# A change to a kernel

A Trainium2 kernel in raw Bass. Each change is traced through the code before it is run; then its result is given, and at the end why.

## The inputs

From the reference program:

~~~python
kernel_name = 'mk_sandwich_d1_jaxref_r2_9c4913'
~~~

The reference program's inputs, by name, type and shape:

~~~text
L0_attn_x: float32 [4, 2048, 512]
L0_attn_Wq: float32 [512, 512]
L0_attn_Wk: float32 [512, 512]
L0_attn_Wv: float32 [512, 512]
L0_attn_Wg: float32 [512, 512]
L0_attn_Wb: float32 [512, 512]
L0_attn_Wa: float32 [16, 512]
L0_attn_dt_bias: float32 [16]
L0_attn_A_log: float32 [16]
L0_attn_norm_w: float32 [32]
L0_attn_Wo: float32 [512, 512]
L0_attn_bo: float32 [512]
L0_ffn_col_emb: float32 [16, 512]
L0_ffn_gate_w1: float32 [512, 256]
L0_ffn_gate_b1: float32 [256]
L0_ffn_gate_w2: float32 [256, 16]
L0_ffn_gate_b2: float32 [16]
L0_ffn_W_cols: float32 [16, 512, 128]
L0_ffn_b_cols: float32 [16, 128]
L0_ffn_proj_w: float32 [2048, 512]
L0_ffn_proj_b: float32 [512]
L0_ffn_ln_g: float32 [512]
L0_ffn_ln_b: float32 [512]
~~~

## The kernel

This version passes the check below. Parts that the changes do not touch are left out, as marked.

~~~python
import math
from contextlib import ExitStack
import concourse.bass as bass
from concourse import mybir
F32 = mybir.dt.float32
I32 = mybir.dt.int32
U32 = mybir.dt.uint32
ALU = mybir.AluOpType
ACT = mybir.ActivationFunctionType
AX = mybir.AxisListType
B, L, D = 4, 2048, 512
H, DH = 16, 32
P = 128
KD = D // P
HP = P // DH
T = 64
NT = L // T
BL = P // T
TB = B // BL
BT = B * T
C = DH
NC = T // C
CS = C // 2
G = KD * B
NP = 5
E, N = 16, 128
HID = 256
ROWS = B * L
XSW = D + 4
SHARE = ROWS + 2 * P
PADROW = E // 2 * SHARE
MQ = 4
NM = -(-(ROWS // P + E - 1) // MQ) * MQ
RSQRT_GUESS = float(0x5f3759df)
NEG = -1.0e30
WID = [CS - 1 - s for s in range(CS - 1)]
# ... lines 37 to 40 left out
GU = G // 2
NW = 3
TURNS = [("pair", 0, 1, i) for i in range(len(PACKS))] + [
    ("xT", 0), ("xT", 1), ("qk", 0), ("rms", 0), ("alpha",), ("qk", 1), ("rms", 1), ("ss", 0)] + [
    ("pair", 1, 0, i) for i in range(len(PACKS))] + [
    ("wo", 0), ("wo", 1), ("qk", 2), ("ss", 1), ("G", 0), ("G", 1), ("qk", 3)] + [
    ("pair", 1, 1, i) for i in range(len(PACKS))] + [
    ("ss", 2), ("gate", 0), ("ss", 3), ("gate", 1), ("beta", 0), ("xfT", 0), ("xfT", 1), ("beta", 1), ("hid",)] + [
    ("pair", 0, 0, i) for i in range(len(PACKS))] + [
    ("v", 0), ("logits",), ("v", 1), ("rank",)]
BANK = {use: n % NW for n, use in enumerate(TURNS)}
class Chain:
    def __init__(self, eng, sem):
        self.eng, self.sem, self.n = eng, sem, 0
    def __call__(self, ins, behind=0):
        self.n += 1
        ins.then_inc(self.sem, 1)
        self.eng.wait_ge(self.sem, self.n - behind)
    def restart(self):
        self.eng.sem_inc(self.sem, -self.n)
        self.n = 0
def sandwich_kernel(nc, x, w_in, wa, dt_bias, a_log, norm_w, wo, bo, col_emb, gw1, gb1, gw2, gb2,
                    w_cols, b_cols, proj_w, proj_b, ln_g, ln_b,
                    c_sq, c_sel, c_mask, c_iota, c_pad, c_tok, c_row, c_col, out, xs_dram):
    with ExitStack() as ctx:
        def sb(name, shape, dt=F32):
            return ctx.enter_context(nc.sbuf_tensor(name, shape, dt))
        def ps(name, shape):
            return ctx.enter_context(nc.psum_tensor(name, shape, F32))
        def sem(name):
            return ctx.enter_context(nc.semaphore(name))
        squares = sb("squares", [P, 5, P])
        ident, blk1, ucum, ustrict, ones = (squares[:, i, :] for i in range(5))
# ... lines 74 to 76 left out
        w_sb = sb("w_sb", [P, KD, NP * D])
        wa_sb = sb("wa_sb", [P, KD, H])
        dtb = sb("dtb", [P, H])
        neg_a = sb("neg_a", [P, H])
        nw = sb("nw", [P, 1])
        wo_sb = sb("wo_sb", [P, KD, D])
        bo_sb = sb("bo_sb", [P, D])
        gw1_sb = sb("gw1_sb", [P, KD, HID])
        gb1_sb = sb("gb1_sb", [P, HID // P])
        gw2_sb = sb("gw2_sb", [P, HID // P, E])
        gb2_sb = sb("gb2_sb", [P, E])
        ceT = sb("ceT", [P, KD, E])
# ... lines 89 to 94 stand in the diff
        stats = sb("stats", [P, TB, 6])
        mv = sb("mv", [P, TB, 2])
        ve = sb("ve", [P, TB])
        rstd = sb("rstd", [P, TB])
        nt1 = sb("nt1", [P, TB])
        nmr = sb("nmr", [P, TB])
        x_rstd = sb("x_rstd", [P, TB])
        x_nmr = sb("x_nmr", [P, TB])
        alog = sb("alog", [P, 4, TB * H])
        la = sb("la", [P, TB, H])
# ... lines 105 to 109 left out
        qr = [sb(f"qr{n}", [P, GU * T]) for n in range(2)]
# ... lines 111 to 115 left out
        A = [sb(f"A{c}", [P, G, 2, C]) for c in range(NC)]
# ... lines 117 to 126 left out
        y = sb("y", [P, TB, D])
        x1 = sb("x1", [P, TB, D])
# ... lines 129 to 135 left out
        slot = sb("slot", [P, TB], I32)
# ... lines 137 to 142 left out
        xfT = xn[:].rearrange("p b d -> p (b d)").rearrange("p (k t) -> p k t", k=KD)
# ... lines 144 to 152 left out
        def side_by_side(flat, at, n, width):
            return [flat[:, at + i * width:at + (i + 1) * width] for i in range(n)]
        wc = [a.rearrange("p (k n) -> p k n", k=KD) for a in side_by_side(w_flat, 0, MQ, D)]
        pw = side_by_side(w_flat, MQ * D, MQ, D)
        pb_sb, lg_sb, lb_sb = side_by_side(w_flat, 2 * MQ * D, 3, D)
        xs = side_by_side(w_flat, (2 * MQ + 3) * D, MQ, XSW)
        pad = w_flat[:, (2 * MQ + 3) * D + MQ * XSW:(2 * MQ + 3) * D + (MQ + 1) * XSW]
        xsb = [a[:, n * D:(n + 1) * D] for a in (vT_flat, beta_flat) for n in range(2)]
        ya = [a[:, n * D:(n + 1) * D] for a in (eg_flat, dec_flat) for n in range(2)]
        z = side_by_side(sel_flat, 0, MQ, D)
# ... lines 163 to 179 stand in the diff
        uq = ps("uq", [P, G, C])
        su = ps("su", [P, G, DH])
        kkq_flat = kkq[:].rearrange("p g a t -> p (g a t)")
        m_tp = [w[:] for w in work[0:2]]
        m_hp = [a[:].rearrange("p g t -> p (g t)")[:, 0:P] for a in (uk, uq)]
        m_yp = [kkq_flat[:, n * D:(n + 1) * D] for n in range(2)]
        loaded = sem("loaded")
        dve_step, act_step, pool_step = sem("dve_step"), sem("act_step"), sem("pool_step")
        names = """x_loaded xt_free xres_loaded x1_free x1_ready store_done
            x_norm_ready norm_ready xn_ready xT_full xT_ready alpha_full la_e_ready la_l_ready la_ready lax_ready
            G_full g_copied gT_ready diff_ready dec_ready eg_ready
            qk_full q_sq_ready ss_full q_r_ready qraw_free kq_free kq_ready_pe kq_ready_p
            v_full beta_full gate_full vb_ready beta_ready vb_free gate_ready sg_free
            pair_full pr_copied pr_ready pairs_free kkq_full kkq_free A_ready kt_ready kd_ready kqd_ready
            uk_full uq_free corr_full delT_ready S_ready S_ready_p su_full Sd_ready o_full
            o_sq_ready rms_full o_r_ready ctx_raw o_copied ctx_ready wo_full zn_ready y_ready
# ... lines 196 to 202 stand in the diff
        work_free = [sem(f"work{i}_free") for i in range(NW)]
        def bank(*use):
            return work[BANK[use]][:]
        def bank_free(*use):
            return work_free[BANK[use]]
        def unit(a, hp):
            return a[:, hp * GU:(hp + 1) * GU]
        def flat(a):
            return a.rearrange("p g t -> p (g t)")
        def per_chunk(a):
            return a.rearrange("p (g c t) -> p g c t", g=GU, c=NC)
        block = ctx.enter_context(nc.Block())
# ... lines 215 to 217 left out
        loads = [
            (squares[:], c_sq), (sel[:], c_sel), (mask[:], c_mask), (iota[:], c_iota), (tok0[:], c_tok), (krow[:], c_row), (col[:], c_col),
# ... lines 220 to 230 left out
        def _(sp):
            for dst, src in loads:
                sp.dma_start(dst, src).then_inc(loaded, 16)
            def load_tokens(i):
                sp.wait_ge(s["xt_free"], 1)
                sp.sem_inc(s["xt_free"], -1)
                for bl in range(BL):
                    sp.dma_start(xt[bl * T:(bl + 1) * T], x_v[bl, bass.ds(i, 1)].rearrange("i t b d -> (i t) b d"))\
                        .then_inc(s["x_loaded"], 16)
            def add_and_store(i):
                sp.wait_ge(s["x1_free"], 1)
                sp.sem_inc(s["x1_free"], -1)
                for bl in range(BL):
                    sp.dma_start(x1[bl * T:(bl + 1) * T], x_v[bl, bass.ds(i, 1)].rearrange("i t b d -> (i t) b d"))\
                        .then_inc(s["xres_loaded"], 16)
                sp.wait_ge(s["x1_ready"], 1)
                sp.sem_inc(s["x1_ready"], -1)
                for bl in range(BL):
                    sp.dma_start(out_v[bl, bass.ds(i, 1)].rearrange("i t b d -> (i t) b d"), x1[bl * T:(bl + 1) * T])\
                        .then_inc(s["store_done"], 16)
                sp.wait_ge(s["store_done"], 16 * BL)
                sp.sem_inc(s["store_done"], -(16 * BL))
            load_tokens(0)
            load_tokens(1)
            with sp.Fori(0, NT - 2) as i:
# ... lines 256 to 260 left out
            sp.wait_ge(s["table_ready"], 1)
            sp.sem_inc(s["table_ready"], -1)
            for dst, src in ((pad, c_pad), (pb_sb, proj_b.partition_broadcast(P)), (lg_sb, ln_g.partition_broadcast(P)),
                             (lb_sb, ln_b.partition_broadcast(P))):
                sp.dma_start(dst, src).then_inc(s["m_pad"], 16)
            sp.wait_ge(s["m_pad"], 64)
            sp.sem_inc(s["m_pad"], -64)
            for e in range(E):
                behind = nc.sync.value_load(cnt[0:1, e:e + 1], min_val=0, max_val=PADROW)
                sp.dma_start(xs_dram[bass.ds(behind, P)], pad).then_inc(s["m_pad"], 16)
            sp.dma_start(xs_dram[PADROW:PADROW + P], pad).then_inc(s["m_pad"], 16)
            sp.wait_ge(s["m_pad"], 16 * (E + 1))
            sp.sem_inc(s["m_pad"], -(16 * (E + 1)))
            sp.wait_ge(s["scat_done"], 16 * TB * NT)
            with sp.Fori(0, NM // MQ) as q:
                for u in range(MQ):
                    e_m = nc.sync.value_load(tab[0:1, 0, bass.ds(q * MQ + u, 1)], min_val=0, max_val=E - 1)
# ... lines 278 to 283 stand in the diff
                    sp.dma_start(wc[u], w_cols[bass.ds(e_m, 1)].rearrange("e (k p) n -> p (e k) n", p=P))\
                        .then_inc(m_wc[u], 16)
                    sp.dma_start(bc[:, u:u + 1], b_cols[bass.ds(e_m, 1)].rearrange("e n o -> (e n) o"))\
                        .then_inc(m_wc[u], 16)
                    sp.dma_start(pw[u], proj_w[bass.ds(e_m, 1)].rearrange("e n d -> (e n) d")).then_inc(m_wc[u], 16)
        @block.tensor
        def _(pe):
            def into(*use):
                pe.wait_ge(bank_free(*use), 1)
                pe.sem_inc(bank_free(*use), -1)
                return bank(*use)
            def project(name, j, hp, half):
# ... lines 296 to 298 left out
                for f in range(KD):
                    mm = pe.matmul(w[:, half * BT:(half + 1) * BT], w_sb[:, f, j * D + hg * P:j * D + (hg + 1) * P],
                                   xT[:, f, :], start=(f == 0), stop=(f == KD - 1))
                if half:
                    mm.then_inc(s[name + "_full"], 1)
# ... lines 304 to 308 left out
            def turn(name, src, n):
                w = into(name, n)
                for half in range(2):
                    f = 2 * n + half
                    for tb in range(TB):
                        mm = pe.transpose(w[:, half * BT + tb * P:half * BT + (tb + 1) * P], src[:, tb, f * P:(f + 1) * P], ident)
                mm.then_inc(s[name + "_full"], 1)
            def on_tiles(half, full, product):
                for g in range(half * GU, (half + 1) * GU):
                    for h in range(HP):
                        mm = product(g, slice(DH * h, DH * h + DH), slice(DH * h, DH * h + CS))
                if half and full:
                    mm.then_inc(s[full], 1)
# ... lines 322 to 327 left out
            def spread_pairs(c, j, i):
                w = into("pair", c, j, i)
                o = 0
                for t0 in PACKS[i]:
                    n = G * WID[t0]
                    mm = pe.matmul(w[:, o:o + n], sel[:, j * CS + t0, :], A[c][:, :, 0, j * CS + t0 + 1:(j + 1) * CS],
                                   start=(o == 0), stop=True, skip_group_check=True)
                    o += n
                mm.then_inc(s["pair_full"], 1)
# ... lines 337 to 368 left out
            def log_alpha(tb):
                w = bank("alpha") if tb else into("alpha")
                for f in range(KD):
                    mm = pe.matmul(w[:, tb * H:(tb + 1) * H], xT[:, f, tb * P:(tb + 1) * P], wa_sb[:, f, :],
                                   start=(f == 0), stop=(f == KD - 1))
                if tb == TB - 1:
                    mm.then_inc(s["alpha_full"], 1)
            def decays(hp):
                w = into("G", hp)
                for half in range(2):
                    hg = 2 * hp + half
                    for tb in range(TB):
                        mm = pe.matmul(w[:, half * BT + tb * P:half * BT + (tb + 1) * P],
                                       lax[:, tb, hg * HP:(hg + 1) * HP, :].rearrange("p h e -> p (h e)"), ucum,
                                       start=True, stop=True)
                mm.then_inc(s["G_full"], 1)
# ... lines 385 to 389 left out
            def output_projection(tb):
                w = into("wo", tb)
                for hg in range(KD):
                    mm = pe.matmul(w, flat(ctxT[:, hg * B + tb * BL:hg * B + (tb + 1) * BL, :]), wo_sb[:, hg, :],
                                   start=(hg == 0), stop=(hg == KD - 1))
                mm.then_inc(s["wo_full"], 1)
            def gate_hidden():
                w = into("hid")
                for n in range(HID // P):
                    for f in range(KD):
                        mm = pe.matmul(w[:, n * BT:(n + 1) * BT], gw1_sb[:, f, n * P:(n + 1) * P], xfT[:, f, :],
                                       start=(f == 0), stop=(f == KD - 1))
                mm.then_inc(s["hid_full"], 1)
            def gate_logits(tb):
# ... lines 404 to 407 left out
                tok = slice(tb * P, (tb + 1) * P)
                for f in range(KD):
                    pe.matmul(w[:, tb * 2 * E:tb * 2 * E + E], xfT[:, f, tok], ceT[:, f, :],
                              start=(f == 0), stop=(f == KD - 1))
                for n in range(HID // P):
                    mm = pe.matmul(w[:, tb * 2 * E + E:(tb + 1) * 2 * E], hT[:, n, tok], gw2_sb[:, n, :],
                                   start=(n == 0), stop=(n == HID // P - 1))
                if tb == TB - 1:
                    mm.then_inc(s["logits_full"], 1)
            def ranks():
# ... lines 418 to 425 left out
                for tb in range(TB):
                    mm = pe.matmul(w[:, TB * E:(TB + 1) * E], ones, oh[:, tb, :], start=False, stop=(tb == TB - 1),
                                   skip_group_check=True)
                mm.then_inc(s["rank_full"], 1)
# ... lines 430 to 574 left out
            pe.wait_ge(loaded, ALL)
            pe.wait_ge(s["ce_n"], 1)
            pe.sem_inc(s["ce_n"], -1)
            for k in range(KD):
                mm = pe.transpose(work[0][:, k * E:(k + 1) * E], ce[:, k * P:(k + 1) * P], ident[0:E, 0:E])
            mm.then_inc(s["ce_T"], 1)
            step(1, False, False, True)
            step(0, True, False, True)
            with pe.Fori(0, NT // 2 - 1):
                step(1, True, True, True)
                step(0, True, True, True)
# ... lines 586 to 619 stand in the diff
            def load_ln_exp():
                nc.scalar.preload_act_table_set("natural_log_exp_and_others")
            def norm_tokens(dst, src, r, nm, ready):
                for tb in range(TB):
                    link(nc.scalar.activation(dst[:, tb, 0:D], src[:, tb, :], ACT.Identity,
                                              scale=r[:, tb:tb + 1], bias=nm[:, tb:tb + 1]))
                    act.sem_inc(ready, 1)
            def copy_pairs(c, j):
                act.wait_ge(s["pairs_free"], 1)
                act.sem_inc(s["pairs_free"], -1)
                for i, pack in enumerate(PACKS):
# ... lines 631 to 633 left out
                    link(nc.scalar.activation(pairs[j][:, OFF[pack[0]]:OFF[pack[0]] + n], bank("pair", c, j, i)[:, 0:n], ACT.Copy))
                    act.sem_inc(bank_free("pair", c, j, i), 1)
                act.sem_inc(s["pr_copied"], 1)
            def copy_outputs(c):
                act.wait_ge(s["o_full"], 1)
                act.sem_inc(s["o_full"], -1)
                link(nc.scalar.activation(oT[:, :, c * C:(c + 1) * C], uq[:], ACT.Copy))
                act.sem_inc(s["uq_free"], 1)
            def copy_turned(name, dst, ready, n):
                act.wait_ge(s[name + "_full"], 1)
                act.sem_inc(s[name + "_full"], -1)
                link(nc.scalar.activation(dst[:, 2 * n:2 * n + 2, :].rearrange("p k t -> p (k t)"), bank(name, n), ACT.Copy))
                act.sem_inc(bank_free(name, n), 1)
                act.sem_inc(ready, 1)
            def copy_and_square(n):
# ... lines 649 to 652 left out
                link(nc.scalar.activation(qraw[n % 2][:], bank("qk", n), ACT.Copy))
# ... lines 654 to 656 left out
            def inverse_norm(n):
                r = qr[n % 2][:]
# ... lines 659 to 662 left out
                nc.scalar.activation(r, r, ACT.Exp, scale=-0.5, **({"bias": lnq[:]} if n < 2 else {}))\
                    .then_inc(s["q_r_ready"], 1)
            def copy_decays(hp, p_next):
# ... lines 666 to 668 left out
                link(nc.scalar.activation(gsb[hp], w, ACT.Copy))
# ... lines 670 to 681 left out
            def inverse_rms(hp):
                r = qr[hp][:]
                act.wait_ge(s["rms_full"], 1)
                act.sem_inc(s["rms_full"], -1)
                link(nc.scalar.activation(r, bank("rms", hp), ACT.Ln, scale=1.0 / DH, bias=eps6[:]))
# ... lines 687 to 692 left out
            def copy_values(hp):
                act.wait_ge(s["v_full"], 1)
                act.sem_inc(s["v_full"], -1)
                link(nc.scalar.activation(flat(unit(vT, hp)), bank("v", hp), ACT.Copy))
                act.sem_inc(bank_free("v", hp), 1)
            def step(p, chain, after, ahead):
# ... lines 699 to 716 left out
                if ahead:
# ... lines 718 to 720 left out
                    nc.scalar.activation(alog[:, 3, :], alog[:, 2, :], ACT.Ln, bias=1.0).then_inc(s["la_l_ready"], 1)
# ... lines 722 to 756 left out
                if after:
# ... lines 758 to 761 left out
                    for tb in range(TB):
                        link(nc.scalar.activation(junk[:, tb, :], xfw[:, tb, 0:D], ACT.Square, accum_out=ssq[:, tb:tb + 1]))
# ... lines 764 to 780 left out
                if after:
                    act.wait_ge(s["hid_full"], 1)
                    act.sem_inc(s["hid_full"], -1)
                    for n in range(HID // P):
                        link(nc.scalar.activation(hT[:, n, :], bank("hid")[:, n * BT:(n + 1) * BT], ACT.Gelu, bias=gb1_sb[:, n:n + 1]))
# ... lines 786 to 807 left out
            link(nc.scalar.activation(neg_a[:], neg_a[:], ACT.Exp))
            act.sem_inc(s["setup_a"], 1)
            link(nc.scalar.activation(junk[0:E, 0, :], ce, ACT.Square, accum_out=ce_s[:, 0:1]))
            act.sem_inc(s["ce_sq"], 1)
            link.restart()
            step(1, False, False, True)
            step(0, True, False, True)
            with act.Fori(0, NT // 2 - 1):
                step(1, True, True, True)
                step(0, True, True, True)
# ... lines 818 to 837 stand in the diff
            link = Chain(pool, pool_step)
            def decay_state(p, c):
                pool.wait_ge(s["S_ready_p"], 1)
                pool.sem_inc(s["S_ready_p"], -1)
                nc.gpsimd.tensor_tensor(Sd[:], S[:], eg_end[p][:, :, c:c + 1].to_broadcast([P, G, DH]), ALU.mult)\
                    .then_inc(s["Sd_ready"], 1)
            def decay_k_and_q(c):
                link(nc.gpsimd.tensor_tensor(kqd[c][:], kq[:, :, c], eg[:, :, c * C:(c + 1) * C].unsqueeze(2).to_broadcast([P, G, 2, C]),
                                             ALU.mult))
                pool.sem_inc(s["kqd_ready"], 1)
            def pairs_times_beta(c, j):
                pool.wait_ge(s["pr_copied"], 1)
                pool.sem_inc(s["pr_copied"], -1)
                for t0 in range(CS - 1):
                    a = pairs[j][:, OFF[t0]:OFF[t0] + G * WID[t0]].rearrange("p (g t) -> p g t", g=G)
                    t = c * C + j * CS + t0 + 1
                    ins = nc.gpsimd.tensor_tensor(a, a, beta[:, :, t:t + WID[t0]], ALU.mult)
                ins.then_inc(s["pr_ready"], 1)
            def step(p, chain, after, ahead, added):
                if chain:
# ... lines 858 to 863 left out
                    for c in range(NC):
                        link(nc.gpsimd.tensor_tensor(kd[c][:], kd[c][:], dec[:, :, c * C + C - 1:c * C + C].to_broadcast([P, G, C]),
                                                     ALU.mult))
                        pool.sem_inc(s["kd_ready"], 1)
                if ahead:
                    pool.wait_ge(s["la_ready"], 1)
                    pool.sem_inc(s["la_ready"], -1)
                    nc.gpsimd.tensor_copy(lax, la[:].unsqueeze(3).to_broadcast([P, TB, H, DH])).then_inc(s["lax_ready"], 1)
                if after:
                    for hp in range(2):
                        pool.wait_ge(s["o_copied"], 1)
                        pool.sem_inc(s["o_copied"], -1)
                        nc.gpsimd.tensor_tensor(unit(ctxT, hp), unit(ctxT, hp), unit(silu[1 - p], hp), ALU.mult)\
# ... lines 877 to 879 left out
                if after:
                    pool.wait_ge(s["xres_loaded"], 16 * BL)
                    pool.sem_inc(s["xres_loaded"], -(16 * BL))
                    for tb in range(TB):
                        pool.wait_ge(s["zn_ready"], 1)
                        pool.sem_inc(s["zn_ready"], -1)
                        link(nc.gpsimd.tensor_tensor(x1[:, tb, :], x1[:, tb, :], y[:, tb, :], ALU.add))
                    pool.sem_inc(s["y_ready"], 1)
                    pool.sem_inc(s["x1_ready"], 1)
                if ahead:
                    for hp in range(2):
# ... lines 891 to 893 left out
                        link(nc.gpsimd.tensor_tensor(d, gsb[hp], gT[hp], ALU.subtract))
                        dt = d.rearrange("p (n t) -> p n t", t=C)
                        link(nc.gpsimd.tensor_tensor(dt, dt, mask[:].unsqueeze(1).to_broadcast([P, GU * NC, C]), ALU.add))
# ... lines 897 to 906 left out
                    pool.wait_ge(s["beta_ready"], 2)
                    pool.sem_inc(s["beta_ready"], -2)
                    pairs_times_beta(0, 0)
                if after:
                    pool.wait_ge(s["slot_ready"], 1)
                    pool.sem_inc(s["slot_ready"], -1)
                    for tb in range(TB):
                        nc.gpsimd.indirect_dma_start(
                            xs_dram, bass.IndirectOffsetOnAxis(ap=slot[:, tb:tb + 1].bitcast(U32), axis=0),
                            xfw[:, tb, :], None).then_inc(s["scat_done"], 16)
# ... lines 917 to 922 stand in the diff
            pool.sem_inc(s["base_ready"], 1)
            for n in ("xt_free", "x1_free", "kkq_free", "uq_free", "sg_free", "S_ready_p"):
                pool.sem_inc(s[n], 1)
            for f in work_free:
                pool.sem_inc(f, 1)
            for n in ("pairs_free", "qraw_free"):
                pool.sem_inc(s[n], 2)
            link.restart()
            ROW = 16 * TB
            step(1, False, False, True, None)
            step(0, True, False, True, None)
            with pool.Fori(0, NT // 2 - 1) as i:
                step(1, True, True, True, i * (2 * ROW) + ROW)
                step(0, True, True, True, i * (2 * ROW) + 2 * ROW)
            step(1, True, True, False, (NT - 1) * ROW)
            step(0, False, True, False, NT * ROW)
# ... lines 939 to 968 stand in the diff
            link = Chain(dve, dve_step)
            v = nc.vector
            turns = (slice(0, G // 2), slice(G // 2, G))
            def rsqrt(r, var, t):
                link(v.tensor_scalar(r.bitcast(I32), var.bitcast(I32), -0.5, RSQRT_GUESS, ALU.mult, ALU.add))
                for _ in range(3):
                    link(v.tensor_tensor(t, r, r, ALU.mult))
                    link(v.scalar_tensor_tensor(t, t, -0.5, var, ALU.mult, ALU.mult))
                    link(v.scalar_tensor_tensor(r, t, 1.5, r, ALU.add, ALU.mult))
            def token_stats(src, tb):
                link(v.bn_stats(stats[:, tb, :], src[:, tb, :]))
                link(v.bn_aggr(mv[:, tb, :], stats[:, tb, :]))
            def token_norm(r, nm, ready):
                link(v.tensor_scalar(ve[:], mv[:, :, 1], 1e-5, None, ALU.add))
                rsqrt(r[:], ve[:], nt1[:])
                link(v.scalar_tensor_tensor(nm[:], mv[:, :, 0], -1.0, r[:], ALU.mult, ALU.mult))
# ... lines 985 to 991 left out
            def decay_products(c):
                dve.wait_ge(s["kkq_full"], 1)
                dve.sem_inc(s["kkq_full"], -1)
                link(v.tensor_tensor(A[c][:], kkq[:], dec[:, :, c * C:(c + 1) * C].unsqueeze(2).to_broadcast([P, G, 2, C]), ALU.mult))
                dve.sem_inc(s["kkq_free"], 1)
                dve.sem_inc(s["A_ready"], 1)
            def solve_half(c, j):
                h = slice(j * CS, (j + 1) * CS)
                th = slice(c * C + j * CS, c * C + (j + 1) * CS)
                for g in turns:
                    link(v.tensor_tensor(Ut[:, g], vT[:, g, th], uk[:, g, h], ALU.subtract), behind=1)
                for g in turns:
                    link(v.tensor_tensor(U[:, g, h], Ut[:, g], beta[:, g, th], ALU.mult), behind=1)
# ... lines 1005 to 1009 left out
                for t0 in range(CS - 1):
                    n, at = WID[t0], j * CS + t0
                    pr = pairs[j][:, OFF[t0]:OFF[t0] + G * n].rearrange("p (g t) -> p g t", g=G)
                    for g in turns:
                        link(v.tensor_tensor(Ut[:, g, 0:n], pr[:, g], U[:, g, at:at + 1].to_broadcast([P, G // 2, n]),
                                             ALU.mult), behind=1)
                    for g in turns:
                        link(v.tensor_tensor(U[:, g, at + 1:at + 1 + n], U[:, g, at + 1:at + 1 + n], Ut[:, g, 0:n],
                                             ALU.subtract), behind=1)
# ... lines 1019 to 1022 left out
            def add_to_state():
# ... lines 1024 to 1027 left out
                link(v.tensor_tensor(S[:], Sd[:], su[:], ALU.add))
                dve.sem_inc(s["S_ready"], 1)
                dve.sem_inc(s["S_ready_p"], 1)
            def scale(n):
# ... lines 1032 to 1034 left out
                link(v.tensor_tensor(unit(kq, hp)[:, :, :, 1 - j, :], per_chunk(qraw[n % 2][:]), per_chunk(qr[n % 2][:]), ALU.mult))
# ... lines 1036 to 1038 left out
            def alpha_argument():
                dve.wait_ge(s["alpha_full"], 1)
                dve.sem_inc(s["alpha_full"], -1)
                link(v.tensor_tensor(alog[:, 0, :].rearrange("p (b h) -> p b h", b=TB),
                                     bank("alpha")[:, 0:TB * H].rearrange("p (b h) -> p b h", b=TB),
                                     dtb[:].unsqueeze(1).to_broadcast([P, TB, H]), ALU.add))
                dve.sem_inc(bank_free("alpha"), 1)
                link(v.scalar_tensor_tensor(alog[:, 1, :], alog[:, 0, :], -1.0, alog[:, 0, :], ALU.mult, ALU.max))
                dve.sem_inc(s["la_e_ready"], 1)
            def log_alpha():
                dve.wait_ge(s["la_l_ready"], 1)
                dve.sem_inc(s["la_l_ready"], -1)
                link(v.scalar_tensor_tensor(alog[:, 1, :], alog[:, 0, :], 0.0, alog[:, 3, :], ALU.max, ALU.add))
                link(v.tensor_tensor(la[:], alog[:, 1, :].rearrange("p (b h) -> p b h", b=TB),
                                     neg_a[:].unsqueeze(1).to_broadcast([P, TB, H]), ALU.mult))
                dve.sem_inc(s["la_ready"], 1)
            def normed_outputs(hp):
                dve.wait_ge(s["o_r_ready"], 1)
                dve.sem_inc(s["o_r_ready"], -1)
                link(v.scalar_tensor_tensor(flat(unit(ctxT, hp)), flat(unit(oT, hp)), nw[:], qr[hp][:], ALU.mult, ALU.mult))
                dve.sem_inc(s["ctx_raw"], 1)
                dve.sem_inc(s["o_copied"], 1)
            def choose_columns():
# ... lines 1062 to 1064 left out
                link(v.tensor_tensor(lt[:, 1], lw[:, :, 1, :], gb2_sb[:].unsqueeze(1).to_broadcast([P, TB, E]), ALU.add))
                dve.sem_inc(s["lg_ready"], 1)
                link(v.tensor_tensor(lt[:, 0], lw[:, :, 0, :], rstd[:].unsqueeze(2).to_broadcast([P, TB, E]), ALU.mult))
# ... lines 1068 to 1070 left out
                link(v.tensor_scalar(lt[:, 1], lt[:, 1], 0.5, 0.5, ALU.mult, ALU.add))
                link(v.tensor_tensor(lt[:, 0], lt[:, 0], lt[:, 1], ALU.add))
                link(v.tensor_reduce(l1[:, 0, :], lt[:, 0], AX.X, ALU.max))
                link(v.tensor_tensor(lt[:, 2], lt[:, 0], l1[:, 0, :].unsqueeze(2).to_broadcast([P, TB, E]), ALU.subtract))
                dve.sem_inc(s["d_ready"], 1)
                link(v.tensor_scalar(lt[:, 4], lt[:, 2], 0.0, -float(E), ALU.is_ge, ALU.mult))
                link(v.tensor_tensor(lt[:, 4], lt[:, 4], iota[:].unsqueeze(1).to_broadcast([P, TB, E]), ALU.add))
                link(v.tensor_reduce(l1[:, 1, :], lt[:, 4], AX.X, ALU.min))
                link(v.tensor_tensor(oh[:], lt[:, 4], l1[:, 1, :].unsqueeze(2).to_broadcast([P, TB, E]), ALU.is_equal))
# ... lines 1080 to 1082 left out
                link(v.tensor_reduce(l1[:, 2, :], lt[:, 3], AX.X, ALU.add))
                link(v.reciprocal(xfw[:, :, D], l1[:, 2, :]))
                link(v.tensor_copy(xfw[:, :, D + 1], tokf[:]))
                link(v.tensor_scalar(tokf[:], tokf[:], float(T), None, ALU.add))
                link(v.memset(xfw[:, :, D + 2:XSW], 0.0))
            def rows_of_tokens():
# ... lines 1089 to 1091 left out
                link(v.tensor_tensor(lt[:, 5], w[:, 0:TB * E].rearrange("p (b e) -> p b e", b=TB),
                                     base[:].unsqueeze(1).to_broadcast([P, TB, E]), ALU.add))
                link(v.tensor_tensor(base[:], base[:], w[:, TB * E:(TB + 1) * E], ALU.add))
                dve.sem_inc(bank_free("rank"), 1)
                link(v.tensor_tensor(lt[:, 5], lt[:, 5], col[:, 1, :].unsqueeze(1).to_broadcast([P, TB, E]), ALU.mult))
                link(v.tensor_tensor(lt[:, 5], lt[:, 5], col[:, 0, :].unsqueeze(1).to_broadcast([P, TB, E]), ALU.add))
                link(v.tensor_tensor(lt[:, 5], lt[:, 5], oh[:], ALU.mult))
                link(v.tensor_reduce(slotf[:], lt[:, 5], AX.X, ALU.add))
                link(v.tensor_copy(slot[:], slotf[:]))
                dve.sem_inc(s["slot_ready"], 1)
            def step(p, chain, after, ahead):
# ... lines 1103 to 1128 left out
                if after:
                    for tb in range(TB):
                        dve.wait_ge(s["wo_full"], 1)
                        dve.sem_inc(s["wo_full"], -1)
                        link(v.tensor_tensor(y[:, tb, :], bank("wo", tb), bo_sb[:], ALU.add))
# ... lines 1134 to 1156 left out
                if ahead:
                    scale(2)
                    scale(3)
                    for hp in range(2):
                        dve.wait_ge(s["gate_ready"], 1)
                        dve.sem_inc(s["gate_ready"], -1)
                        link(v.tensor_tensor(flat(unit(silu[1 - p], hp)), bank("gate", hp), sg[:], ALU.mult))
# ... lines 1164 to 1174 left out
                if after:
# ... lines 1176 to 1178 left out
                    rsqrt(rstd[:], ve[:], nt1[:])
# ... lines 1180 to 1187 left out
            link(v.memset(lnq[:], -0.5 * math.log(DH)))
# ... lines 1189 to 1191 left out
            link(v.tensor_scalar(neg_a[:], neg_a[:], -1.0, None, ALU.mult))
# ... lines 1193 to 1195 left out
            rsqrt(ce_s[:, 2:3], ce_s[:, 1:2], ce_s[:, 3:4])
            link(v.tensor_scalar(ce, ce, ce_s[:, 2:3], None, ALU.mult))
# ... lines 1198 to 1200 left out
            link(v.tensor_copy(ceT[:].rearrange("p k e -> p (k e)"), work[0][:, 0:KD * E]))
            dve.wait_ge(s["base_ready"], 1)
            dve.sem_inc(s["base_ready"], -1)
            link(v.tensor_copy(tokf[:], tok0[:]))
            next_tokens_norm()
            link.restart()
            step(1, False, False, True)
            step(0, True, False, True)
            with dve.Fori(0, NT // 2 - 1):
                step(1, True, True, True)
                step(0, True, True, True)
# ... lines 1212 to 1218 stand in the diff
            link(v.tensor_reduce(tb[:, 0, :], tb2[:], AX.X, ALU.add))
            link(v.tensor_copy(tb[:, 1, :], tb[:, 0, :]))
            for e in range(1, E):
                link(v.tensor_tensor(tb[:, 1, e:e + 1], tb[:, 1, e:e + 1], tb[:, 1, e - 1:e], ALU.add))
            link(v.tensor_tensor(tb2[:], tb[:, 1, :].unsqueeze(2).to_broadcast([P, E, P]),
                                 krow[:].unsqueeze(1).to_broadcast([P, E, P]), ALU.is_le))
            link(v.tensor_reduce(tabf[:, 1, :], tb2[:].rearrange("p e m -> p m e"), AX.X, ALU.add))
            for n, step in ((2, tb[:, 0, :]), (3, col[:, 3, :]), (4, col[:, 4, :])):
                link(v.tensor_tensor(tb3[:], tb2[:], step.unsqueeze(2).to_broadcast([P, E, P]), ALU.mult))
                link(v.tensor_reduce(tabf[:, n, :], tb3[:].rearrange("p e m -> p m e"), AX.X, ALU.add))
            link(v.tensor_tensor(tabf[:, 2, :], krow[:], tabf[:, 2, :], ALU.subtract))
            link(v.tensor_scalar(tabf[:, 4, :], tabf[:, 4, :], 1.0, float(P), ALU.add, ALU.mult))
            link(v.tensor_tensor(tabf[:, 4, :], tabf[:, 4, :], tabf[:, 2, :], ALU.mult))
# ... lines 1232 to 1267 stand in the diff
    e = np.arange(E)
    front, sign = e // 2 * SHARE, 1 - 2 * (e % 2)
    first = np.where(e % 2, front + SHARE - 1, front)
    behind = np.where(e % 2, first + 1 - P, first)
    return np.stack([first, sign, behind, np.diff(behind, append=PADROW), np.diff(sign, append=0)])
def constants():
    import numpy as np
    p = np.arange(P)
    same = (p[:, None] // DH) == (p[None, :] // DH)
    squares = np.stack([np.eye(P), same, same & (p[:, None] <= p[None, :]), p[:, None] < p[None, :],
# ... lines 1278 to 1282 left out
    pad[:, D + 1] = 2 * ROWS
    tok = (np.arange(TB)[None, :] * BL + p[:, None] // T) * L + p[:, None] % T
    row = np.broadcast_to(p, (P, P))
    col = np.broadcast_to(column_rows(), (P, 5, E))
    return {n: np.ascontiguousarray(a, dtype=np.float32) for n, a in
            dict(c_sq=squares, c_sel=sel, c_mask=mask, c_iota=iota, c_pad=pad, c_tok=tok, c_row=row, c_col=col).items()}
def kernel(**inputs):
# ... lines 1290 to 1293 left out
    laid = {
# ... lines 1295 to 1299 left out
        "w_cols": a["ffn_W_cols"], "b_cols": a["ffn_b_cols"][:, :, None], "proj_w": a["ffn_proj_w"].reshape(E, N, D),
# ... lines 1301 to 1304 left out
    for name, v in laid.items():
        arrays[f"in_{name}"] = v = np.ascontiguousarray(v)
        args[name] = nc.dram_tensor(f"in_{name}", v.shape, mybir.dt.from_np(v.dtype), kind="ExternalInput").ap()
    out = nc.dram_tensor("out", (B, L, D), F32, kind="ExternalOutput").ap()
# ... lines 1309 to 1311 left out
~~~

## The check

Each version is built for the chip and then run in the instruction-level simulator with its race detector on. The run must end, and the outputs must be finite and agree with the reference within bounds. A version can fail by a data race, a semaphore race, a deadlock, NaN or inf, wrong values, a read of memory that it has not written, or a refusal by the build. The simulator fills memory that was never written with NaN and refuses most reads of bytes that still belong to an earlier tile.

## Change 1, to the kernel above

~~~diff
--- before.py
+++ after.py
@@ -89,6 +89,7 @@
         ce_s = sb("ce_s", [E, 4])
         eps6 = sb("eps6", [P, 1])
         lnq = sb("lnq", [P, 1])
+        minus_half = sb("minus_half", [P, 1])
         xt = sb("xt", [P, TB, D])
         xn = sb("xn", [P, TB, D])
         xT = sb("xT", [P, KD, BT])
@@ -163,17 +164,27 @@
         xsT = [a.rearrange("p (k t) -> p k t", k=KD) for a in side_by_side(kq_flat, 0, 2, D)]
         hm = side_by_side(kq_flat, 2 * D, 2, P)
         tb2, tb3 = (a.rearrange("p (e m) -> p e m", e=E) for a in side_by_side(sel_flat, 0, 2, E * P))
-        tb = sb("tb", [P, 10, E])
         krow = sb("krow", [P, P])
         col = sb("col", [P, 5, E])
-        tab = sb("tab", [P, 2, P], I32)
-        cnt = sb("cnt", [P, E], I32)
-        toki = sb("toki", [P, MQ], I32)
-        bc = sb("bc", [P, MQ])
-        mst = sb("mst", [P, 2, 6])
-        mmv = sb("mmv", [P, 2, 2])
-        ms = sb("ms", [P, 2, MQ, 2])
-        mt = sb("mt", [P, 3, 2])
+        at = 0
+        def in_qr(*shape, dt=F32):
+            nonlocal at
+            n = math.prod(shape)
+            a, at = qr[0][:, at:at + n], at + n
+            dims = {f"d{i}": d for i, d in enumerate(shape)}
+            names = " ".join(dims)
+            return a.bitcast(dt).rearrange(f"p ({names}) -> p {names}", **dims)
+        tb = in_qr(3, E)
+        tab = in_qr(2, P, dt=I32)
+        cnt = in_qr(E, dt=I32)
+        toki = in_qr(MQ, dt=I32)
+        bc = in_qr(MQ)
+        wtok = in_qr(MQ, 2)
+        mst = in_qr(2, 6)
+        ymv = in_qr(MQ, 2)
+        yr = in_qr(MQ)
+        zmv = in_qr(MQ, 2)
+        zr = in_qr(MQ)
         work = [ps(f"work{i}", [P, 512]) for i in range(NW)]
         kkq = ps("kkq", [P, G, 2, C])
         uk = ps("uk", [P, G, C])
@@ -196,7 +207,7 @@
             xf_ready xfT_full xfT_ready ss_ready hid_full h_ready logits_full lg_ready sig_ready d_ready e_ready
             oh_ready rank_full slot_ready scat_done
             ce_sq ce_n ce_T base_ready setup_v setup_a table_ready
-            m_xs_p m_xsb m_t m_t_free m_xsT m_h m_h_free m_hm m_y m_y_free m_n m_free m_wfree m_add m_pad
+            m_xs_p m_xsb m_t m_t_free m_xsT m_h m_h_free m_hm m_y m_y_free m_v m_r m_n m_free m_t_done m_wfree m_add m_pad
             """.split()
         s = {n: sem(n) for n in names}
         m_xs, m_wc = ([sem(f"{n}{u}") for u in range(MQ)] for n in ("m_xs", "m_wc"))
@@ -278,6 +289,8 @@
                     r_m = nc.sync.value_load(tab[0:1, 1, bass.ds(q * MQ + u, 1)], min_val=0, max_val=PADROW)
                     sp.wait_ge(s["m_free"], 1)
                     sp.sem_inc(s["m_free"], -1)
+                    sp.wait_ge(s["m_t_done"], 1)
+                    sp.sem_inc(s["m_t_done"], -1)
                     sp.dma_start(xs[u], xs_dram[bass.ds(r_m, P)]).then_inc(m_xs[u], 16)
                     sp.wait_ge(s["m_wfree"], 1)
                     sp.sem_inc(s["m_wfree"], -1)
@@ -586,34 +599,36 @@
             step(1, True, True, False)
             step(0, False, True, False)
             with pe.Fori(0, NM // MQ):
-                for pair in range(MQ // 2):
-                    tiles = (2 * pair, 2 * pair + 1)
-                    for u in tiles:
-                        pe.wait_ge(m_xs[u], 16)
-                        pe.sem_inc(m_xs[u], -16)
-                        pe.sem_inc(s["m_xs_p"], 1)
-                        pe.wait_ge(s["m_t_free"], 1)
-                        pe.sem_inc(s["m_t_free"], -1)
-                        for f in range(KD):
-                            mm = pe.transpose(m_tp[u % 2][:, f * P:(f + 1) * P], xs[u][:, f * P:(f + 1) * P], ident)
-                        mm.then_inc(s["m_t"], 1)
-                    for u in tiles:
-                        pe.wait_ge(m_wc[u], 48)
-                        pe.sem_inc(m_wc[u], -48)
-                        pe.wait_ge(s["m_xsT"], 1)
-                        pe.sem_inc(s["m_xsT"], -1)
-                        pe.wait_ge(s["m_h_free"], 1)
-                        pe.sem_inc(s["m_h_free"], -1)
-                        for f in range(KD):
-                            mm = pe.matmul(m_hp[u % 2], wc[u][:, f, :], xsT[u % 2][:, f, :],
-                                           start=(f == 0), stop=(f == KD - 1))
-                        mm.then_inc(s["m_h"], 1)
-                    for u in tiles:
-                        pe.wait_ge(s["m_hm"], 1)
-                        pe.sem_inc(s["m_hm"], -1)
-                        pe.wait_ge(s["m_y_free"], 1)
-                        pe.sem_inc(s["m_y_free"], -1)
-                        pe.matmul(m_yp[u % 2], hm[u % 2], pw[u], start=True, stop=True).then_inc(s["m_y"], 1)
+                def turn_rows(u):
+                    pe.wait_ge(m_xs[u], 16)
+                    pe.sem_inc(m_xs[u], -16)
+                    pe.sem_inc(s["m_xs_p"], 1)
+                    pe.wait_ge(s["m_t_free"], 1)
+                    pe.sem_inc(s["m_t_free"], -1)
+                    for f in range(KD):
+                        mm = pe.transpose(m_tp[u % 2][:, f * P:(f + 1) * P], xs[u][:, f * P:(f + 1) * P], ident)
+                    mm.then_inc(s["m_t"], 1)
+                def neurons(u):
+                    pe.wait_ge(m_wc[u], 48)
+                    pe.sem_inc(m_wc[u], -48)
+                    pe.wait_ge(s["m_xsT"], 1)
+                    pe.sem_inc(s["m_xsT"], -1)
+                    pe.wait_ge(s["m_h_free"], 1)
+                    pe.sem_inc(s["m_h_free"], -1)
+                    for f in range(KD):
+                        mm = pe.matmul(m_hp[u % 2], wc[u][:, f, :], xsT[u % 2][:, f, :],
+                                       start=(f == 0), stop=(f == KD - 1))
+                    mm.then_inc(s["m_h"], 1)
+                def columns_result(u):
+                    pe.wait_ge(s["m_hm"], 1)
+                    pe.sem_inc(s["m_hm"], -1)
+                    pe.wait_ge(s["m_y_free"], 1)
+                    pe.sem_inc(s["m_y_free"], -1)
+                    pe.matmul(m_yp[u % 2], hm[u % 2], pw[u], start=True, stop=True).then_inc(s["m_y"], 1)
+                for stage, u in ((turn_rows, 0), (turn_rows, 1), (neurons, 0), (neurons, 1), (turn_rows, 2), (columns_result, 0),
+                                 (turn_rows, 3), (columns_result, 1), (neurons, 2), (neurons, 3), (columns_result, 2),
+                                 (columns_result, 3)):
+                    stage(u)
         @block.scalar
         def _(act):
             link = Chain(act, act_step)
@@ -818,20 +833,22 @@
             step(1, True, True, False)
             step(0, False, True, False)
             with act.Fori(0, NM // MQ):
-                for pair in range(MQ // 2):
-                    tiles = (2 * pair, 2 * pair + 1)
-                    for u in tiles:
-                        act.wait_ge(s["m_t"], 1)
-                        act.sem_inc(s["m_t"], -1)
-                        link(nc.scalar.activation(xsT[u % 2].rearrange("p k t -> p (k t)"), m_tp[u % 2], ACT.Copy))
-                        act.sem_inc(s["m_t_free"], 1)
-                        act.sem_inc(s["m_xsT"], 1)
-                    for u in tiles:
-                        act.wait_ge(s["m_h"], 1)
-                        act.sem_inc(s["m_h"], -1)
-                        link(nc.scalar.activation(hm[u % 2], m_hp[u % 2], ACT.Gelu, bias=bc[:, u:u + 1]))
-                        act.sem_inc(s["m_h_free"], 1)
-                        act.sem_inc(s["m_hm"], 1)
+                def copy_turned_rows(u):
+                    act.wait_ge(s["m_t"], 1)
+                    act.sem_inc(s["m_t"], -1)
+                    act.sem_inc(s["m_t_done"], 1)
+                    link(nc.scalar.activation(xsT[u % 2].rearrange("p k t -> p (k t)"), m_tp[u % 2], ACT.Copy))
+                    act.sem_inc(s["m_t_free"], 1)
+                    act.sem_inc(s["m_xsT"], 1)
+                def activate(u):
+                    act.wait_ge(s["m_h"], 1)
+                    act.sem_inc(s["m_h"], -1)
+                    link(nc.scalar.activation(hm[u % 2], m_hp[u % 2], ACT.Gelu, bias=bc[:, u:u + 1]))
+                    act.sem_inc(s["m_h_free"], 1)
+                    act.sem_inc(s["m_hm"], 1)
+                for stage, u in ((copy_turned_rows, 0), (copy_turned_rows, 1), (activate, 0), (activate, 1),
+                                 (copy_turned_rows, 2), (copy_turned_rows, 3), (activate, 2), (activate, 3)):
+                    stage(u)
                 link.restart()
         @block.gpsimd
         def _(pool):
@@ -917,6 +934,7 @@
                     pool.wait_ge(s["scat_done"], added)
                 link.restart()
             pool.wait_ge(loaded, ALL)
+            link(nc.gpsimd.memset(minus_half[:], -0.5))
             link(nc.gpsimd.memset(S[:], 0.0))
             pool.sem_inc(s["S_ready"], 1)
             link(nc.gpsimd.memset(base[:], 0.0))
@@ -939,30 +957,44 @@
             def add_bias(u):
                 pool.wait_ge(s["m_xs_p"], 1)
                 pool.sem_inc(s["m_xs_p"], -1)
-                nc.gpsimd.tensor_tensor(xsb[u], xs[u][:, 0:D], pb_sb, ALU.add).then_inc(s["m_xsb"], 1)
-            def four_tiles(q, last):
+                link(nc.gpsimd.tensor_copy(wtok[:, u, :], xs[u][:, D:D + 2]))
+                link(nc.gpsimd.tensor_tensor(xsb[u], xs[u][:, 0:D], pb_sb, ALU.add))
+                pool.sem_inc(s["m_xsb"], 1)
+                pool.sem_inc(s["m_free"], 1)
+            def inverse_std(r, mv, pair):
+                two = slice(2 * pair, 2 * pair + 2)
+                link(nc.gpsimd.tensor_scalar(r[:, two], mv[:, two, 1], 1e-5, None, ALU.add))
+                link(nc.gpsimd.tensor_tensor(r[:, two], r[:, two], minus_half[:].to_broadcast([P, 2]), ALU.pow))
+            def four_tiles(last, added):
+                for pair in range(MQ // 2):
+                    pool.wait_ge(s["m_v"], 1)
+                    pool.sem_inc(s["m_v"], -1)
+                    inverse_std(yr, ymv, pair)
+                    pool.sem_inc(s["m_r"], 1)
                 for pair in range(MQ // 2):
                     tiles = (2 * pair, 2 * pair + 1)
-                    if pair:
-                        pool.wait_ge(s["m_add"], q * (16 * MQ) + 32)
-                    if not (last and pair):
-                        for u in tiles:
-                            add_bias((u + 2) % MQ)
+                    if added is not None:
+                        pool.wait_ge(s["m_add"], added - 32 + 32 * pair)
+                    token = wtok[:, tiles[0]:tiles[1] + 1, 1]
+                    link(nc.gpsimd.tensor_tensor(toki[:, tiles[0]:tiles[1] + 1], token, token, ALU.max))
+                    pool.wait_ge(s["m_n"], 1)
+                    pool.sem_inc(s["m_n"], -1)
+                    inverse_std(zr, zmv, pair)
                     for u in tiles:
-                        pool.wait_ge(s["m_n"], 1)
-                        pool.sem_inc(s["m_n"], -1)
-                        link(nc.gpsimd.tensor_scalar(z[u], ya[u], ms[:, 0, u, 0:1], ms[:, 1, u, 0:1], ALU.mult, ALU.add))
-                        link(nc.gpsimd.tensor_copy(toki[:, u:u + 1], xs[u][:, D + 1:D + 2]))
-                        pool.sem_inc(s["m_free"], 1)
+                        link(nc.gpsimd.tensor_scalar(z[u], ya[u], zmv[:, u, 0:1], zr[:, u:u + 1], ALU.subtract, ALU.mult))
                         nc.gpsimd.indirect_dma_start(
                             out_rows, bass.IndirectOffsetOnAxis(ap=toki[:, u:u + 1].bitcast(U32), axis=0), z[u], None,
                             bounds_check=ROWS - 1, oob_is_err=False, compute_op=ALU.add).then_inc(s["m_add"], 16)
+                    if not last:
+                        for u in tiles:
+                            add_bias(u)
                 link.restart()
-            for u in range(2):
+            for u in range(MQ):
                 add_bias(u)
-            with pool.Fori(0, NM // MQ - 1) as q:
-                four_tiles(q, False)
-            four_tiles(NM // MQ - 1, True)
+            four_tiles(False, None)
+            with pool.Fori(0, NM // MQ - 2) as q:
+                four_tiles(False, q * (16 * MQ) + 16 * MQ)
+            four_tiles(True, (NM // MQ - 1) * (16 * MQ))
             pool.wait_ge(s["m_add"], 16 * NM)
         @block.vector
         def _(dve):
@@ -1212,7 +1244,7 @@
             step(1, True, True, False)
             step(0, False, True, False)
             link(v.tensor_tensor(tb[:, 2, :], base[:], col[:, 1, :], ALU.mult))
-            link(v.tensor_tensor(cnt[:], tb[:, 2, :], col[:, 2, :], ALU.add))
+            link(v.tensor_tensor(cnt, tb[:, 2, :], col[:, 2, :], ALU.add))
             link(v.tensor_scalar(tabf[:, 0, :], krow[:], float(P), None, ALU.mult))
             link(v.tensor_tensor(tb2[:], base[:].unsqueeze(2).to_broadcast([P, E, P]),
                                  tabf[:, 0, :].unsqueeze(1).to_broadcast([P, E, P]), ALU.is_gt))
@@ -1232,36 +1264,32 @@
             link(v.tensor_tensor(tab[:, 1, :], tabf[:, 3, :], tabf[:, 4, :], ALU.add))
             link(v.tensor_scalar(tab[:, 0, :], tabf[:, 1, :], float(E - 1), None, ALU.min))
             dve.sem_inc(s["table_ready"], 1)
-            for n, free in (("m_free", MQ), ("m_wfree", MQ), ("m_t_free", 2), ("m_h_free", 2), ("m_y_free", 2)):
+            for n, free in (("m_free", MQ), ("m_t_done", MQ), ("m_wfree", MQ), ("m_t_free", 2), ("m_h_free", 2), ("m_y_free", 2)):
                 dve.sem_inc(s[n], free)
             link.restart()
             with dve.Fori(0, NM // MQ):
-                def row_stats(u):
+                def row_stats(mv, u):
                     link(v.bn_stats(mst[:, u % 2], ya[u]))
-                    link(v.bn_aggr(mmv[:, u % 2], mst[:, u % 2]))
-                def row_rsqrt(r):
-                    link(v.tensor_scalar(mt[:, 0], mmv[:, :, 1], 1e-5, None, ALU.add))
-                    rsqrt(r, mt[:, 0], mt[:, 1])
+                    link(v.bn_aggr(mv[:, u], mst[:, u % 2]))
                 for pair in range(MQ // 2):
-                    tiles = (2 * pair, 2 * pair + 1)
-                    for u in tiles:
+                    for u in (2 * pair, 2 * pair + 1):
                         dve.wait_ge(s["m_xsb"], 1)
                         dve.sem_inc(s["m_xsb"], -1)
                         dve.wait_ge(s["m_y"], 1)
                         dve.sem_inc(s["m_y"], -1)
                         dve.sem_inc(s["m_wfree"], 1)
-                        link(v.scalar_tensor_tensor(ya[u], m_yp[u % 2], xs[u][:, D:D + 1], xsb[u], ALU.mult, ALU.add))
+                        link(v.scalar_tensor_tensor(ya[u], m_yp[u % 2], wtok[:, u, 0:1], xsb[u], ALU.mult, ALU.add))
                         dve.sem_inc(s["m_y_free"], 1)
-                        row_stats(u)
-                    row_rsqrt(mt[:, 2])
-                    for u in tiles:
-                        link(v.scalar_tensor_tensor(ya[u], ya[u], mmv[:, u % 2, 0:1], lg_sb, ALU.subtract, ALU.mult))
-                        link(v.scalar_tensor_tensor(ya[u], ya[u], mt[:, 2, u % 2:u % 2 + 1], lb_sb, ALU.mult, ALU.add))
-                        row_stats(u)
-                    r = ms[:, 0, 2 * pair:2 * pair + 2, 0]
-                    row_rsqrt(r)
-                    link(v.scalar_tensor_tensor(ms[:, 1, 2 * pair:2 * pair + 2, 0], mmv[:, :, 0], -1.0, r, ALU.mult, ALU.mult))
-                    dve.sem_inc(s["m_n"], 2)
+                        row_stats(ymv, u)
+                    dve.sem_inc(s["m_v"], 1)
+                for pair in range(MQ // 2):
+                    dve.wait_ge(s["m_r"], 1)
+                    dve.sem_inc(s["m_r"], -1)
+                    for u in (2 * pair, 2 * pair + 1):
+                        link(v.scalar_tensor_tensor(ya[u], ya[u], ymv[:, u, 0:1], lg_sb, ALU.subtract, ALU.mult))
+                        link(v.scalar_tensor_tensor(ya[u], ya[u], yr[:, u:u + 1], lb_sb, ALU.mult, ALU.add))
+                        row_stats(zmv, u)
+                    dve.sem_inc(s["m_n"], 1)
                 link.restart()
 def column_rows():
     import numpy as np
~~~

### Trace

1. The hunks in order.
 - Adds `minus_half` [P,1].
 - Carves `tb`, `tab`, `cnt`, `toki`, `bc`, `wtok`, `mst`, `ymv`, `yr`, `zmv`, `zr` from `qr[0]`.
 - Adds semaphores `m_v`, `m_r`, `m_t_done`.
 - SP waits `m_t_done` besides `m_free` before it loads `xs[u]`.
 - PE runs the stages in a staggered order over `m_tp`, `m_hp`, `m_yp`.
 - ACT uses a matching order and increments `m_t_done`.
 - Pool sets `minus_half`; `add_bias` copies `wtok` and frees `xs`; `inverse_std` uses pow; `four_tiles` has new `m_add` thresholds; the loop is peeled at both ends.
 - DVE writes `cnt` without `[:]`, gives `m_t_done` 4 initial credits, and splits the row work into two passes.

2. Does the carve fit? GU = 8 and T = 64, so `qr[0]` has 512 words. The sum is 48+256+16+4+4+8+12+8+4+8+4 = 372. `tb` shrinks to 3 rows, and the printed uses are rows 0, 1 and 2. All sizes are 4 bytes, so each bitcast stays aligned. SBUF use falls. It fits.

3. Is `qr[0]` still live when `tb` is written? The printed readers are `scale` and `normed_outputs`, both earlier on DVE with `link`. ACT's writes precede them through `o_r_ready` and the norm handshake. SP reads `cnt` after `table_ready`. `bc` and `wtok` are written only after SP has passed that point. Some lines of `step` are left out; the printed ones show no later user.

4. New names. `minus_half` is written by a linked Pool memset before any pow. `wtok[:, u]` is written in `add_bias` with `link`, ahead of `m_xsb`, and DVE reads it after that wait. The `max` of the token with itself gives a float value converted to int32, at most 2·ROWS = 16384, which is exact. Pool's operands are all in SBUF. The Trainium skill does not say whether Pool accepts pow; nothing printed refuses it.

5. Can SP overwrite `xs[u]` early? For the fifth tile, `m_free` has had 4 credits taken and needs `add_bias(0)` finished. `m_t_done` needs ACT past the first `m_t`, which the last transpose increments. DVE no longer reads `xs`. Both readers are covered.

6. PE and ACT buffers.
 - `turn_rows(2)` writes `m_tp[0]` and needs the third `m_t_free`, hence copy 0 finished.
 - `copy_turned_rows(2)` rewrites `xsT[0]` after `activate(0)` has waited for `neurons(0)`.
 - `activate(2)` rewrites `hm[0]` after `neurons(2)`, which stands behind `columns_result(0)` in PE order. "TensorE: Matmul & The Clock Gate" in the Trainium skill states that matmuls complete in program order. The reader is done.
 - `columns_result(2)` writes `m_yp[0]` after DVE's third `m_y_free` credit.

7. Can the wider lookahead deadlock? Pool first needs four `m_xs_p`. PE reaches `turn_rows(3)` after one `columns_result`, which one of the 2 initial `m_y_free` credits permits. In a middle trip Pool blocks in `add_bias(2)` and `add_bias(3)` for the next trip. DVE has by then taken all four `m_y` of this trip, so PE can enter the next trip and again needs one output bank before `turn_rows(3)`. ACT needs nothing from Pool there. In the last trip `add_bias` is skipped. The trips are 1 + 18 + 1 = 20 = 80/4. No cycle appears.

8. Row buffers. DVE rewrites `ya[u]` of trip q+1 after `m_xsb`, which Pool raises after the linked `z[u]` operation of trip q. `xsb[u]` is rewritten after `m_n`, once DVE has read it. `yr` of the next trip is written after `m_v`, behind DVE's second pass. `zmv` is rewritten after the next `m_r`, behind Pool's last read. These close.

9. `z[u]` and `toki` are read by the accumulating DMA, so a rewrite needs completion. Before the change the line was `pool.wait_ge(s["m_add"], q * (16 * MQ) + 32)` at pair 1.
 - Trip 0: issued 2 DMAs, 32 possible, wait 32.
 - Trip 1: issued 6, 96 possible, wait 96.
 - Each wait asked for everything issued, so only one set of increments could meet it. Pair 0 of the next trip relied on the same wait.

10. Now the line is `pool.wait_ge(s["m_add"], added - 32 + 32 * pair)`.
 - Trip 0, `added` None: no wait, four DMAs issued, 64 increments possible.
 - Trip 1, pair 0, `added` = 64: wait 32 with 64 possible. It is meant to cover DMAs 0 and 1, before `z[0]`, `z[1]` and `toki[:, 0:2]` are rewritten.
 - Trip 1, pair 1: DMAs 4 and 5 were just issued, 96 possible, wait 64.
 - A middle trip, 10: wait 608 with 640 possible, then 640 with 672.
 - Last trip, `added` = 1216: wait 1184 with 1216 possible, then 1216 with 1248.

11. Do other lines drain pair 1 before that wait? Between the issue and the wait stand `add_bias(2)`, `add_bias(3)`, `m_v` and the yr work. None waits on `m_add`. Only timing makes the older DMAs finish first.

12. Does one queue's order close it? "DMA: Bandwidth & Descriptors" says that a DMA's 16 engines finish independently, and that two DMAs in flight on one semaphore can pass a threshold before the earlier one has fully landed, the later one's early completions filling the count. Being on the same Pool queue is given as no substitute for the full completion count. Here DMA 0 could have 15 increments, DMA 1 15 and DMA 2 2, making 32 with neither earlier DMA complete. The threshold therefore does not name the intended DMAs. If it passes early, `toki` and `z[0]` can be rewritten while still being read.

13. Are there other partial waits to compare? `scat_done` is waited at all rows issued. `m_wc[u]` and `m_xs[u]` are separate per slot. `m_pad` and `store_done` ask for the full count. Of the waits for DMAs, only the new `m_add` waits are intermediate; the final wait of 16·NM = 1280 is full.

14. Weighing: space, lifetimes and progress hold. The `m_add` waits at trip 1, pair 0 and onward can be met by increments of the other pair's DMAs, and the pattern exists on every schedule. An ambiguous semaphore wait is the expected first report, ahead of the data race on `z` and `toki` that follows from it. The values would probably be right in a run with usual timing. The remaining doubt is whether the detector treats DMAs of one Pool queue as completing in order, in which case the version would pass.

Verdict before the run: it fails with a semaphore race (chance of passing: 36 in 100).

### Result

The version was refused by the build.

~~~text
AssertionError: tensor_tensor on nc.gpsimd: an integer max needs in0, in1 and out of one dtype, got dt.float32, dt.float32 and dt.int32 (neuron-cc: NCC_EBIR028 "Integer TensorTensor operation max requires matching dtypes for all operands"); convert first, or use nc.vector.tensor_tensor
  line 1338, in kernel: sandwich_kernel(nc, out=out, xs_dram=xs_dram, **args)
  line 853, in sandwich_kernel: @block.gpsimd
  line 994, in _: four_tiles(False, None)
  line 979, in four_tiles: link(nc.gpsimd.tensor_tensor(toki[:, tiles[0]:tiles[1] + 1], token, token, ALU.max))
~~~

## Trying a fix

The message refuses a Pool `tensor_tensor` whose max has float32 `in0` and `in1` but an int32 `out`. In `four_tiles`, `token` is a slice of `wtok`, which `in_qr(MQ, 2)` leaves float32, while `toki = in_qr(MQ, dt=I32)` is int32. The change replaced the per-tile `tensor_copy` into `toki` by a max of `token` with itself, so this line set the refusal off; step 4 took its conversion as legal. The repair has to convert both token numbers to int32 with an instruction that may change dtype. The version before used Pool's `tensor_copy` from float32 to `toki`, so one copy over both columns serves and stays on Pool. No other printed Pool `tensor_tensor` writes an integer tile; `cnt` and `tab` are written on DVE.

~~~diff
--- before.py
+++ after.py
@@ -977,5 +977,5 @@
                         pool.wait_ge(s["m_add"], added - 32 + 32 * pair)
                     token = wtok[:, tiles[0]:tiles[1] + 1, 1]
-                    link(nc.gpsimd.tensor_tensor(toki[:, tiles[0]:tiles[1] + 1], token, token, ALU.max))
+                    link(nc.gpsimd.tensor_copy(toki[:, tiles[0]:tiles[1] + 1], token))
                     pool.wait_ge(s["m_n"], 1)
                     pool.sem_inc(s["m_n"], -1)
~~~

The copy converts float32 to int32 exactly, since token numbers reach at most 16384, and keeps the same `link`, operands and place in Pool's order, so no count or space changes. `inverse_std` was already built before the refused line, so its pow passed that stage. What the refusal may have hidden is the partial `m_add` wait: 32 asked with 64 possible, where later DMAs on other engines can fill the count. That semaphore race is the larger risk. Chance of passing: 40 in 100.

The patched version failed with a semaphore race.

~~~text
SemaphoreRace: Pool (I-7356) waits for semaphore $208 m_add >= 32, which can be met by Pool (I-7275) (incremented it to 16), Pool (I-7280) (incremented it to 32) and also by Pool (I-7309) (incremented it to 48), Pool (I-7314) (incremented it to 64): on hardware the wait may pass after either.
~~~

### A second try, on top of the first

The first fault is gone: the copy into `toki` builds, and the `m_add` fault that it hid now shows, as steps 10 to 12 found. Pool's wait for `m_add` 32 comes after four DMAs were issued in trip 0. I-7275 and I-7280 bring 32, but I-7309 and I-7314 also add to the count, up to 64. The later increments are ordered neither after the wait nor after those it counts. The set-off line is `pool.wait_ge(s["m_add"], added - 32 + 32 * pair)`, and its pair 1 form has the same slip. A repair must make each wait cover all issued on its semaphore. One semaphore per pair does that and keeps the other pair's DMAs in flight; waiting for all of `m_add` would remove that lookahead.

~~~diff
--- before.py
+++ after.py
@@ -208,5 +208,5 @@
             oh_ready rank_full slot_ready scat_done
             ce_sq ce_n ce_T base_ready setup_v setup_a table_ready
-            m_xs_p m_xsb m_t m_t_free m_xsT m_h m_h_free m_hm m_y m_y_free m_v m_r m_n m_free m_t_done m_wfree m_add m_pad
+            m_xs_p m_xsb m_t m_t_free m_xsT m_h m_h_free m_hm m_y m_y_free m_v m_r m_n m_free m_t_done m_wfree m_add0 m_add1 m_pad
             """.split()
         s = {n: sem(n) for n in names}
@@ -975,5 +975,5 @@
                     tiles = (2 * pair, 2 * pair + 1)
                     if added is not None:
-                        pool.wait_ge(s["m_add"], added - 32 + 32 * pair)
+                        pool.wait_ge(s[f"m_add{pair}"], added)
                     token = wtok[:, tiles[0]:tiles[1] + 1, 1]
                     link(nc.gpsimd.tensor_copy(toki[:, tiles[0]:tiles[1] + 1], token))
@@ -985,5 +985,5 @@
                         nc.gpsimd.indirect_dma_start(
                             out_rows, bass.IndirectOffsetOnAxis(ap=toki[:, u:u + 1].bitcast(U32), axis=0), z[u], None,
-                            bounds_check=ROWS - 1, oob_is_err=False, compute_op=ALU.add).then_inc(s["m_add"], 16)
+                            bounds_check=ROWS - 1, oob_is_err=False, compute_op=ALU.add).then_inc(s[f"m_add{pair}"], 16)
                     if not last:
                         for u in tiles:
@@ -994,7 +994,8 @@
             four_tiles(False, None)
             with pool.Fori(0, NM // MQ - 2) as q:
-                four_tiles(False, q * (16 * MQ) + 16 * MQ)
-            four_tiles(True, (NM // MQ - 1) * (16 * MQ))
-            pool.wait_ge(s["m_add"], 16 * NM)
+                four_tiles(False, q * (8 * MQ) + 8 * MQ)
+            four_tiles(True, (NM // MQ - 1) * (8 * MQ))
+            for pair in range(MQ // 2):
+                pool.wait_ge(s[f"m_add{pair}"], 8 * NM)
         @block.vector
         def _(dve):
~~~

Each trip adds 32 to each of `m_add0` and `m_add1`. In trip n each wait asks for 32n, all that was issued on that semaphore, and the next increments are issued after it; both final waits ask for 640. Before a pair's `toki` and `z` are rewritten, its older DMAs have landed. The new cost is one semaphore, with `m_add` at $208 of the 256 on the core, of which some are reserved. A hidden fault in the staggered stages or the `qr[0]` carve remains the larger risk. Chance of passing: 73 in 100.

The patched version passed the check.

The run confirms the build and the whole check for the two patches together; it was not made on a chip. They cure both faults: the copy makes the conversion, and each `m_add0` or `m_add1` wait asks for all issued on its own semaphore. The other pair's DMAs may stay in flight, so the lookahead stays; the price is one more semaphore. No printed wait on these two is left partial. The second try's "must" is too strict: a wait may also ask for less than was issued where each increment that it does not count is ordered after those that it counts.

## Why change 1 failed

The rule that decides the refusal comes from the build: on `nc.gpsimd`, as the message puts it, an integer `max` needs `in0`, `in1` and `out` of one dtype, and the int32 output suffices to bring that rule in. A copy may convert between dtypes, and the `tensor_copy` into `toki[:, u:u + 1]` protected this place before the change.

The run of the first patch showed a second fault. For a wait for at least a count, an increment that the wait did not count is safe when it is ordered after the wait or after the increments that the wait counted. The later DMAs had neither order: Pool had issued them without having waited for the earlier ones. Before the change, `q * (16 * MQ) + 32` asked for everything issued so far, so no uncounted increment stood ahead of the wait.

On a chip. The build refuses this version, so no program exists and nothing reaches a chip.

The trace in hindsight. Step 4 went wrong. It looked at the new `max` and wrote that it "gives a float value converted to int32, at most 2·ROWS = 16384, which is exact". It took conversion inside a Pool `tensor_tensor` for granted and checked only the size of the value. A two-input `max` of a value with itself was a conversion moved to another instruction, whose dtype rule needed its own check. The float-to-int32 write to `cnt` is on `nc.vector`, so it said nothing about Pool.

Step 3 named too few printed readers of `qr`: the `Exp` in `inverse_norm` on ACT reads `r`, which is `qr[n % 2]`, as well as writing it. No run reported a fault there.

Step 14 consequently ranked a semaphore race first, although a build refusal precedes any run. Behind the refusal the race was real: steps 10 and 12 hold, and the run of the first patch reported the wait of trip 1, pair 0 that step 10 had counted. That run also settles the doubt at the end of step 14, since one Pool queue was not taken as completing in order. The patched version gives each pair its own semaphore.

To carry over. When a change replaces a converting `tensor_copy` on Pool by a `tensor_tensor` such as `max`, compare the dtypes of `in0`, `in1` and `out`: a `max` of float32 inputs with an int32 output is refused by the build. When a change lowers a wait below what has been issued on a semaphore shared by several DMAs, check that each increment the wait does not count is ordered after the wait or after the counted ones. Where it is not, wait for all that was issued, or give each group that is waited for its own semaphore.
